# Time-decay cross attention followed by a top-2 mixture-of-experts feed-forward block

A Trainium2 kernel in raw Bass, and a series of changes to it. Each change is traced through the code, then its result is given.

The kernel handles 4096 rows in eight groups of 512, each made of four 128-row tiles, with `over_groups` running six groups in a loop of two turns and the last two unrolled. Scalar computes exponentials, logarithms, Gelu and the float32r high parts of the down and up weights, `n` and `h`, Vector does the statistics, scans, routing and residuals, Pool does the powers and the low parts of the down and up weights and of `h`, and the tensor engine does the transposes and split-precision matmuls. `xs` holds three group slots, so group g is finished while group g + 1 passes through attention and group g + 2 is loaded. The down and up weights arrive once as float32 and are split into high and low float32r parts by `weight_hi` and `weight_lo`. The engines are ordered by hand-written semaphores, most of whose thresholds in the group body are counted from the group index, and `slot_free` hands `xs` slots back to the loads on the `sync` queue.

## The inputs

The reference program's inputs, by name, type and shape:

~~~text
x: float32 [16, 256, 512]
ctx_2048: float32 [16, 256, 512]
g_xattn: float32 [1]
g_ffn: float32 [1]
L0_xattn_time_decay: float32 [512]
L0_xattn_time_first: float32 [512]
L0_ffn_gate_w: float32 [8, 512]
L0_ffn_wd: float32 [8, 128, 512]
L0_ffn_bd: float32 [8, 128]
L0_ffn_wu: float32 [8, 512, 128]
L0_ffn_bu: float32 [8, 512]
L0_ffn_ws_d: float32 [128, 512]
L0_ffn_bs_d: float32 [128]
L0_ffn_ws_u: float32 [512, 128]
L0_ffn_bs_u: float32 [512]
~~~

## The kernel

This version passes the check below.

~~~python
import numpy as np
import concourse.bass as bass
from concourse import mybir
from contextlib import ExitStack
B, T, C = 16, 256, 512
NE, BOT = 8, 128
P = 128
NH = NE + 1
GT = 512
SEQS = GT // T
NG = B * T // GT
NT = GT // P
NC = C // P
XS = 3
GATE = 2 * NC * NE
KB = 3 * NE + 3
SLOT = T + 1
EPS = 1e-5
O_ID = 0
O_BD = O_ID + P
O_TD = O_BD + NH
O_TF = O_TD + NC
O_GX = O_TF + NC
O_GF = O_GX + 1
O_IOTA = O_GF + 1
O_LOROW = O_IOTA + NE
O_HISIGN = O_LOROW + 1
O_SEL = O_HISIGN + 1
O_GW = O_SEL + NE
N_SMALL = O_GW + NC * NE
NW = NH * NC * BOT // C
W_LOADS = 6
PER_LOAD = 2 * NW // W_LOADS
def build(nc, x, ctx, smalls, bias_rows, w_down, w_up, out):
    F32, F32R, U32 = mybir.dt.float32, mybir.dt.float32r, mybir.dt.uint32
    ACT = mybir.ActivationFunctionType
    ALU = mybir.AluOpType
    AX = mybir.AxisListType
    x_d = x.rearrange("(g t p) c -> g t p c", t=NT, p=P)
    ctx_d = ctx.rearrange("(g t p) c -> g t p c", t=NT, p=P)
    out_d = out.rearrange("(g t p) c -> g t p c", t=NT, p=P)
    stack = ExitStack()
    with stack:
        def sb(name, shape, dt=F32):
            return stack.enter_context(nc.sbuf_tensor(name, shape, dt))
        def ps(name, shape):
            return stack.enter_context(nc.psum_tensor(name, shape, F32))
        def sem(name):
            return stack.enter_context(nc.semaphore(name))
        with nc.sbuf_tensor("w_raw", [P, 2 * NW, C], F32) as w_raw:
            pass
        h_hi = sb("h_hi", [P, NH, GT], F32R)
        h_lo = sb("h_lo", [P, NH, GT], F32R)
        wd_hi = sb("wd_hi", [P, GATE + NH * NC * BOT], F32R)
        wd_lo = sb("wd_lo", [P, NH * NC * BOT], F32R)
        wu_hi = sb("wu_hi", [P, NH, C], F32R)
        wu_lo = sb("wu_lo", [P, NH, C], F32R)
        n_hi = sb("n_hi", [P, NC, GT], F32R)
        n_lo = sb("n_lo", [P, NC, GT], F32R)
        xs = sb("xs", [P, XS, NT, C])
        pk = sb("pk", [P, NT, C])
        cv = sb("cv", [P, NT, C])
        nd = sb("nd", [P, NC, 2, SEQS, SLOT])
        gl = sb("gl", [P, 2, GT])
        combT = sb("combT", [KB, GT], F32R)
        bias_r = sb("bias_r", [KB, C], F32R)
        sm = sb("sm", [P, N_SMALL])
        sel = sb("sel", [KB, NE], F32R)
        decay = sb("decay", [P, NC])
        s_old = sb("s_old", [P, NC])
        s_new = sb("s_new", [P, NC])
        tmp4 = sb("tmp4", [P, NC])
        tg = sb("tg", [P, 4])
        bn = sb("bn", [P, NT, 6])
        mv1 = sb("mv1", [P, NT, 2])
        ve1 = sb("ve1", [P, NT])
        rs1 = sb("rs1", [P, NT])
        nm1 = sb("nm1", [P, NT])
        bn2 = sb("bn2", [P, NT, 6])
        mv2 = sb("mv2", [P, NT, 2])
        ve2 = sb("ve2", [P, NT])
        rs2 = sb("rs2", [P, NT])
        nm2 = sb("nm2", [P, NT])
        mhalf = sb("mhalf", [P, NT])
        lg = sb("lg", [P, NT, NE])
        top = sb("top", [P, NT, 8])
        topi = sb("topi", [P, NT, 8], U32)
        gap = sb("gap", [P, NT])
        th = sb("th", [P, NT])
        wt = sb("wt", [P, 2, NT])
        oh = sb("oh", [P, 2, NT, NE])
        comb = sb("comb", [P, NT, KB], F32R)
        down_ps = ps("down_ps", [P, 2, GT])
        up_ps = ps("up_ps", [P, 2, C])
        work_ps = ps("work_ps", [P, 4, C])
        ident = sm[:, O_ID:O_ID + P]
        ident_k = sm[0:2 * NE, O_ID:O_ID + 2 * NE]
        recip = cv
        bias_raw = gl[0:KB, 0, :]
        logit_sb = gl[0:2 * NE, 1, :]
        def w_parts(n):
            if n < NW:
                return wd_hi[:, GATE + n * C:GATE + (n + 1) * C], wd_lo[:, n * C:(n + 1) * C]
            return wu_hi[:, n - NW, :], wu_lo[:, n - NW, :]
        def down_at(i):
            return work_ps[:, 2, :] if i == NH - 1 else down_ps[:, i % 2, :]
        def normed(t):
            return nd[:, t, 1, :, 0:T]
        def normed_cols(t, c):
            s, at = c * P // T, c * P % T
            return nd[:, t, 1, s, at:at + P]
        def y_cols(c, t):
            s, at = t * P // T, t * P % T
            return nd[:, c, 0, s, at:at + P]
        def halves(ap):
            return ap.rearrange("p (s t) -> p s t", s=SEQS)
        small_in = sem("small_in")
        bias_in = sem("bias_in")
        w_in = [sem(f"w_in{n}") for n in range(W_LOADS)]
        x_in = [sem(f"x_in{t}") for t in range(NT)]
        ctx_in = [sem(f"ctx_in{t}") for t in range(NT)]
        slot_free = [sem(f"slot_free{t}") for t in range(NT)]
        w_hi = sem("w_hi")
        w_split = sem("w_split")
        u_split = sem("u_split")
        tanh_done = sem("tanh_done")
        decay_step = sem("decay_step")
        scales_done = sem("scales_done")
        tg_done = sem("tg_done")
        const_step = sem("const_step")
        bn1_step = sem("bn1_step")
        ve1_done = sem("ve1_done")
        rs1_done = sem("rs1_done")
        nm1_done = sem("nm1_done")
        p_done = sem("p_done")
        pv_done = sem("pv_done")
        t_done = sem("t_done")
        sc_done = sem("sc_done")
        scan_done = sem("scan_done")
        nd_done = sem("nd_done")
        ln_done = sem("ln_done")
        r0_done = sem("r0_done")
        dr_done = sem("dr_done")
        r1_done = sem("r1_done")
        y_done = sem("y_done")
        yT_done = sem("yT_done")
        x1_done = sem("x1_done")
        bn2_step = sem("bn2_step")
        ve2_done = sem("ve2_done")
        rs2_done = sem("rs2_done")
        nm2_done = sem("nm2_done")
        hn_done = sem("hn_done")
        hT_done = sem("hT_done")
        n_hi_done = sem("n_hi_done")
        n_lo_done = sem("n_lo_done")
        logit_done = sem("logit_done")
        logit_out = sem("logit_out")
        lgT_done = sem("lgT_done")
        gate_step = sem("gate_step")
        th_done = sem("th_done")
        combT_ps = sem("combT_ps")
        combT_sb = sem("combT_sb")
        cb_done = sem("cb_done")
        down_done = sem("down_done")
        gelu_done = sem("gelu_done")
        mult_done = sem("mult_done")
        h_hi_done = sem("h_hi_done")
        h_lo_done = sem("h_lo_done")
        up_done = sem("up_done")
        fin_done = sem("fin_done")
        GS = 20
        CONSTS = 10
        block = stack.enter_context(nc.Block())
        def early(eng, value):
            if not isinstance(value, int):
                eng.compute_val(value)
            return value
        def over_groups(eng, body):
            with eng.Fori(0, NG // XS) as turn:
                for j in range(XS):
                    body(turn * XS + j, j, True, True)
            body(NG - 2, (NG - 2) % XS, True, False)
            body(NG - 1, (NG - 1) % XS, False, False)
        @block.sync
        def _(sp):
            def load_x(g, slot, t):
                sp.dma_start(xs[:, slot, t, :], x_d[g, t, :, :]).then_inc(x_in[t], 16)
            def load_ctx(g, t):
                sp.dma_start(cv[:, t, :], ctx_d[g, t, :, :]).then_inc(ctx_in[t], 16)
            def load_weights(n):
                w, first = (w_down, 0) if n < W_LOADS // 2 else (w_up, NW)
                at = slice(n * PER_LOAD, (n + 1) * PER_LOAD)
                sp.dma_start(w_raw[:, at, :], w[:, (at.start - first) * C:(at.stop - first) * C]
                             .rearrange("p (n c) -> p n c", c=C)).then_inc(w_in[n], 16)
            for t in range(NT):
                load_x(0, 0, t)
            sp.dma_start(sm[:, :], smalls).then_inc(small_in, 16)
            for t in range(NT):
                load_ctx(0, t)
            sp.dma_start(bias_raw, bias_rows).then_inc(bias_in, 16)
            load_weights(0)
            for t in range(NT):
                sp.wait_ge(bn1_step, t + 1)
                load_x(1, 1, t)
            for n in range(1, W_LOADS):
                load_weights(n)
            for t in range(NT):
                sp.wait_ge(y_done, t + 1)
                load_ctx(1, t)
            for t in range(NT):
                sp.wait_ge(bn1_step, 2 * NT + t + 1)
                sp.sem_inc(slot_free[t], 16)
            def body(g, slot, more, ahead):
                if ahead:
                    free, loaded = early(sp, g * 16 + 16), early(sp, g * 16 + 32)
                    for t in range(NT):
                        sp.wait_ge(slot_free[t], free)
                        sp.wait_ge(x_in[t], loaded)
                        load_x(g + 2, (slot + 2) % XS, t)
                    for t in range(NT):
                        sp.wait_ge(y_done, g * NC + NC + t + 1)
                        load_ctx(g + 2, t)
                for t in range(NT):
                    sp.wait_ge(fin_done, g * NT + t + 1)
                    sp.dma_start(out_d[g, t, :, :], xs[:, slot, t, :]).then_inc(slot_free[t], 16)
            over_groups(sp, body)
            for t in range(NT):
                sp.wait_ge(slot_free[t], NG * 16 + 16)
        @block.tensor
        def _(pe):
            def transpose_chunk(G, c, first=False):
                pe.wait_ge(p_done, G * NT + NT)
                pe.wait_ge(pv_done, G * NT + NT)
                if c < 2 and not first:
                    pe.wait_ge(n_hi_done, G * NT)
                    pe.wait_ge(n_lo_done, G * NT)
                    pe.wait_ge(gate_step, G * GS - GS + 1)
                if c >= 2:
                    pe.wait_ge(nd_done, G * NC + c - 1)
                pair = 2 * (c % 2)
                for s, src in enumerate((cv, pk)):
                    for t in range(NT):
                        last = nc.tensor.transpose(work_ps[:, pair + s, t * P:(t + 1) * P],
                                                   src[:, t, c * P:(c + 1) * P], ident)
                last.then_inc(t_done, 1)
            def transpose_y(G):
                pe.wait_ge(y_done, G * NC + NC)
                pe.wait_ge(gelu_done, G * NH)
                for t in range(NT):
                    for c in range(NC):
                        last = nc.tensor.transpose(work_ps[:, t, c * P:(c + 1) * P], y_cols(c, t), ident)
                    last.then_inc(yT_done, 1)
            def transpose_normed(G, pair):
                for t in (2 * pair, 2 * pair + 1):
                    pe.wait_ge(hn_done, G * NT + t + 1)
                    for c in range(NC):
                        last = nc.tensor.transpose(work_ps[:, t, c * P:(c + 1) * P], normed_cols(t, c), ident)
                    last.then_inc(hT_done, 1)
            def gate(G):
                pe.wait_ge(n_hi_done, G * NT + NT)
                pe.wait_ge(n_lo_done, G * NT + NT)
                k = 0
                for c in range(NC):
                    for n in (n_hi, n_lo):
                        last = nc.tensor.matmul(work_ps[:, 3, :], wd_hi[:, c * 2 * NE:c * 2 * NE + P], n[:, c, :],
                                                start=(k == 0), stop=(k == 2 * NC - 1))
                        k += 1
                last.then_inc(logit_done, 1)
            def transpose_logits(G):
                copied = early(pe, G + 1)
                pe.wait_ge(small_in, 16)
                pe.wait_ge(logit_out, copied)
                for t in range(NT):
                    last = nc.tensor.transpose(work_ps[:, 3, 2 * t * NE:2 * (t + 1) * NE],
                                               logit_sb[:, t * P:(t + 1) * P], ident_k)
                last.then_inc(lgT_done, 1)
            def down(g, i, more, between=None):
                if i == 0:
                    pe.wait_ge(n_hi_done, g * NT + NT)
                    pe.wait_ge(n_lo_done, g * NT + NT)
                if i == NH - 1:
                    if more:
                        pe.wait_ge(nd_done, g * NC + 2 * NC)
                elif i >= 2:
                    pe.wait_ge(gelu_done, g * NH + i - 1)
                k = 0
                for c in range(NC):
                    if c == NC // 2 and between:
                        between()
                    at = (i * NC + c) * BOT
                    for w, at, n in ((wd_hi, GATE + at, n_hi), (wd_hi, GATE + at, n_lo), (wd_lo, at, n_hi)):
                        last = nc.tensor.matmul(down_at(i), w[:, at:at + BOT], n[:, c, :],
                                                start=(k == 0), stop=(k == 3 * NC - 1))
                        k += 1
                last.then_inc(down_done, 1)
            def comb_transpose(g):
                pe.wait_ge(gate_step, g * GS + GS)
                for t in range(NT):
                    last = nc.tensor.transpose(up_ps[0:KB, 1, t * P:(t + 1) * P],
                                               comb[:, t, :].bitcast(F32), ident)
                last.then_inc(combT_ps, 1)
            def comb_spread(g, i):
                if i <= 2:
                    pe.wait_ge(combT_sb, g + 1)
                else:
                    pe.wait_ge(mult_done, g * NH + i - 1)
                nc.tensor.matmul(up_ps[:, (i + 1) % 2, :], sel[:, i - 1:i].to_broadcast([KB, P]), combT[:, :],
                                 start=True, stop=True).then_inc(cb_done, 1)
            def up(g, t, between={}):
                if t == 0:
                    pe.wait_ge(w_split, 2 * NW)
                if t < 2:
                    pe.wait_ge(mult_done, g * NH + NH - 1 + t)
                else:
                    pe.wait_ge(fin_done, g * NT + t - 1)
                cols = slice(t * P, (t + 1) * P)
                nc.tensor.matmul(up_ps[:, t % 2, :], combT[:, cols], bias_r[:, :], start=True, stop=False)
                for i in range(NH):
                    if i in between:
                        between[i]()
                    if t == 0:
                        pe.wait_ge(h_hi_done, g * NH + i + 1)
                        pe.wait_ge(h_lo_done, g * NH + i + 1)
                    for k, (h, w) in enumerate(((h_hi, wu_hi), (h_hi, wu_lo), (h_lo, wu_hi))):
                        last = nc.tensor.matmul(up_ps[:, t % 2, :], h[:, i, cols], w[:, i, :],
                                                start=False, stop=(i == NH - 1 and k == 2))
                last.then_inc(up_done, 1)
            pe.wait_ge(small_in, 16)
            for c in range(NC):
                transpose_chunk(0, c, first=True)
            transpose_y(0)
            transpose_normed(0, 0)
            transpose_normed(0, 1)
            pe.wait_ge(w_split, NW)
            pe.wait_ge(const_step, CONSTS)
            gate(0)
            def body(g, slot, more, ahead):
                down(g, 0, more, lambda: transpose_logits(g))
                if more:
                    transpose_chunk(g + 1, 0)
                down(g, 1, more, lambda: comb_transpose(g))
                comb_spread(g, 1)
                for i in range(2, NH):
                    if more and i in (2, 3, 5):
                        transpose_chunk(g + 1, {2: 1, 3: 2, 5: 3}[i])
                    down(g, i, more)
                    comb_spread(g, i)
                up(g, 0)
                up(g, 1)
                if more:
                    up(g, 2, {4: lambda: transpose_y(g + 1)})
                    up(g, 3, {4: lambda: transpose_normed(g + 1, 0), 6: lambda: transpose_normed(g + 1, 1)})
                    gate(g + 1)
                else:
                    up(g, 2)
                    up(g, 3)
            over_groups(pe, body)
        @block.scalar
        def _(act):
            def exp_k(G, slot, t):
                act.wait_ge(nm1_done, G + 1)
                act.wait_ge(t_done, G * NC)
                nc.scalar.activation(pk[:, t, :], xs[:, slot, t, :], ACT.Exp, bias=nm1[:, t:t + 1],
                                     scale=rs1[:, t:t + 1]).then_inc(p_done, 1)
            def scan_copy(G, c):
                act.wait_ge(t_done, G * NC + c + 1)
                act.wait_ge(hT_done, G * NT)
                pair = 2 * (c % 2)
                nc.scalar.activation(nd[:, c, :, :, 1:SLOT],
                                     work_ps[:, pair:pair + 2, :].rearrange("p k (s t) -> p k s t", s=SEQS),
                                     ACT.Copy, scale=s_old[:, c:c + 1]).then_inc(sc_done, 1)
            def first_reciprocals(G):
                for c in range(NC):
                    act.wait_ge(nd_done, G * NC + c + 1)
                    act.wait_ge(t_done, G * NC + NC)
                    nc.scalar.activation(halves(recip[:, c, :]), nd[:, c, 1, :, 0:T], ACT.Ln).then_inc(ln_done, 1)
                for c in range(NC):
                    act.wait_ge(ln_done, G * NC + c + 1)
                    nc.scalar.activation(recip[:, c, :], recip[:, c, :], ACT.Exp, scale=-1.0).then_inc(r0_done, 1)
            def norm(G, slot, t):
                act.wait_ge(nm2_done, 2 * G + t // 2 + 1)
                act.wait_ge(y_done, G * NC + NC)
                nc.scalar.activation(normed(t), halves(xs[:, slot, t, :]), ACT.Identity, bias=nm2[:, t:t + 1],
                                     scale=rs2[:, t:t + 1]).then_inc(hn_done, 1)
            def norm_hi(G, t):
                act.wait_ge(hT_done, G * NT + t + 1)
                act.wait_ge(down_done, G * NH)
                cols = slice(t * P, (t + 1) * P)
                nc.scalar.activation(n_hi[:, :, cols], work_ps[:, t, :].rearrange("p (c n) -> p c n", c=NC), ACT.Copy).then_inc(n_hi_done, 1)
            def gate_act(G):
                act.wait_ge(logit_done, G + 1)
                nc.scalar.activation(logit_sb, work_ps[0:2 * NE, 3, :], ACT.Copy).then_inc(logit_out, 1)
                act.wait_ge(gate_step, G * GS + 6)
                nc.scalar.activation(th[:, :], gap[:, :], ACT.Tanh, scale=0.5).then_inc(th_done, 1)
            def comb_copy(g):
                act.wait_ge(combT_ps, g + 1)
                nc.scalar.activation(combT[:, :], up_ps[0:KB, 1, :], ACT.Copy).then_inc(combT_sb, 1)
            def gelu(g, i):
                act.wait_ge(down_done, g * NH + i + 1)
                if i == 1:
                    act.wait_ge(lgT_done, g + 1)
                if i >= 2:
                    act.wait_ge(h_lo_done, g * NH + i - 1)
                nc.scalar.activation(gl[:, i % 2, :], down_at(i), ACT.Gelu,
                                     bias=sm[:, O_BD + i:O_BD + i + 1]).then_inc(gelu_done, 1)
            def block_hi(g, i):
                act.wait_ge(w_split, 2 * NW)
                act.wait_ge(mult_done, g * NH + i + 1)
                nc.scalar.activation(h_hi[:, i, :], gl[:, i % 2, :], ACT.Copy).then_inc(h_hi_done, 1)
            def weight_hi(n):
                act.wait_ge(w_in[n // PER_LOAD], 16)
                hi, lo = w_parts(n)
                nc.scalar.activation(hi, w_raw[:, n, :], ACT.Copy).then_inc(w_hi, 1)
            def second_half(G, slot):
                for t in range(NT):
                    norm(G, slot, t)
                for t in range(NT):
                    norm_hi(G, t)
            act.wait_ge(small_in, 16)
            nc.scalar.activation(th[:, 0:2], sm[:, O_GX:O_GX + 2], ACT.Tanh).then_inc(tanh_done, 1)
            nc.scalar.activation(tmp4[:, :], sm[:, O_TD:O_TD + NC], ACT.Exp).then_inc(decay_step, 1)
            act.wait_ge(decay_step, 1)
            nc.scalar.activation(decay[:, :], tmp4[:, :], ACT.Exp, scale=-1.0).then_inc(decay_step, 1)
            act.wait_ge(u_split, 2)
            nc.scalar.activation(s_old[:, :], s_old[:, :], ACT.Exp, scale=-1.0).then_inc(scales_done, 1)
            nc.scalar.activation(s_new[:, :], s_new[:, :], ACT.Exp).then_inc(scales_done, 1)
            for t in range(NT):
                exp_k(0, 0, t)
            act.wait_ge(scales_done, 2)
            for n in range(4):
                weight_hi(n)
            for c in range(NC):
                scan_copy(0, c)
                weight_hi(4 + 2 * c)
                weight_hi(5 + 2 * c)
            weight_hi(12)
            first_reciprocals(0)
            for t in range(NT):
                exp_k(1, 1, t)
            for n in range(13, 2 * NW):
                weight_hi(n)
            second_half(0, 0)
            def body(g, slot, more, ahead):
                gate_act(g)
                gelu(g, 0)
                if more:
                    scan_copy(g + 1, 0)
                comb_copy(g)
                for i in range(1, NH):
                    gelu(g, i)
                    if more and i in (1, 2, 4):
                        scan_copy(g + 1, {1: 1, 2: 2, 4: 3}[i])
                    block_hi(g, i - 1)
                block_hi(g, NH - 1)
                if more:
                    first_reciprocals(g + 1)
                if ahead:
                    for t in range(NT):
                        exp_k(g + 2, (slot + 2) % XS, t)
                if more:
                    second_half(g + 1, (slot + 1) % XS)
            over_groups(act, body)
        @block.vector
        def _(dve):
            V = nc.vector
            def stats1(G, slot):
                for t in range(NT):
                    dve.wait_ge(x_in[t], G * 16 + 16)
                    V.bn_stats(bn[:, t, :], xs[:, slot, t, :]).then_inc(bn1_step, 1)
                measured = early(dve, G * 2 * NT + NT)
                dve.wait_ge(small_in, 16)
                dve.wait_ge(bn1_step, measured)
                for t in range(NT):
                    V.bn_aggr(mv1[:, t, :], bn[:, t, :]).then_inc(bn1_step, 1)
                dve.wait_ge(bn1_step, G * 2 * NT + 2 * NT)
                V.tensor_scalar(ve1[:, :], mv1[:, :, 1], EPS, None, ALU.add).then_inc(ve1_done, 1)
            def shift1(G):
                dve.wait_ge(rs1_done, G + 1)
                dve.wait_ge(p_done, G * NT)
                V.scalar_tensor_tensor(nm1[:, :], mv1[:, :, 0], -1.0, rs1[:, :], ALU.mult,
                                       ALU.mult).then_inc(nm1_done, 1)
            def scan(G, c):
                dve.wait_ge(sc_done, G * NC + c + 1)
                V.tensor_copy(nd[:, c, :, :, 0:1], nd[:, c, :, :, 1:2]).then_inc(scan_done, 1)
                dve.wait_ge(scan_done, G * 5 * NC + 5 * c + 1)
                for k in range(2):
                    for s in range(SEQS):
                        V.tensor_tensor_scan(nd[:, c, k, s, 1:SLOT], decay[:, c:c + 1].to_broadcast([P, T]),
                                             nd[:, c, k, s, 1:SLOT], 0.0, ALU.mult, ALU.add).then_inc(scan_done, 1)
                dve.wait_ge(scan_done, G * 5 * NC + 5 * (c + 1))
                pair = 2 * (c % 2)
                V.scalar_tensor_tensor(nd[:, c, :, :, 0:T],
                                       work_ps[:, pair:pair + 2, :].rearrange("p k (s t) -> p k s t", s=SEQS),
                                       s_new[:, c:c + 1], nd[:, c, :, :, 0:T], ALU.mult,
                                       ALU.add).then_inc(nd_done, 1)
            def quotient(G, c):
                dve.wait_ge(dr_done, G * NC + c + 1)
                V.scalar_tensor_tensor(halves(recip[:, c, :]), nd[:, c, 1, :, 0:T], 2.0, halves(recip[:, c, :]),
                                       ALU.subtract, ALU.mult).then_inc(r1_done, 1)
                dve.wait_ge(r1_done, G * NC + c + 1)
                V.tensor_tensor(nd[:, c, 0, :, 0:T], nd[:, c, 0, :, 0:T], halves(recip[:, c, :]),
                                ALU.mult).then_inc(y_done, 1)
            def residual(G, slot, pair):
                for t in (2 * pair, 2 * pair + 1):
                    dve.wait_ge(yT_done, G * NT + t + 1)
                    V.scalar_tensor_tensor(xs[:, slot, t, :], work_ps[:, t, :], tg[:, 0:1], xs[:, slot, t, :],
                                           ALU.mult, ALU.add).then_inc(x1_done, 1)
            def stats2(G, slot, pair):
                for t in (2 * pair, 2 * pair + 1):
                    dve.wait_ge(x1_done, G * NT + t + 1)
                    V.bn_stats(bn2[:, t, :], xs[:, slot, t, :]).then_inc(bn2_step, 1)
                measured = early(dve, G * 2 * NT + 4 * pair + 2)
                dve.wait_ge(small_in, 16)
                dve.wait_ge(bn2_step, measured)
                for t in (2 * pair, 2 * pair + 1):
                    V.bn_aggr(mv2[:, t, :], bn2[:, t, :]).then_inc(bn2_step, 1)
                dve.wait_ge(bn2_step, G * 2 * NT + 4 * pair + 4)
                at = slice(2 * pair, 2 * pair + 2)
                V.tensor_scalar(ve2[:, at], mv2[:, at, 1], EPS, None, ALU.add).then_inc(ve2_done, 1)
            def shift2(G, pair):
                dve.wait_ge(rs2_done, 2 * G + pair + 1)
                dve.wait_ge(hn_done, G * NT)
                at = slice(2 * pair, 2 * pair + 2)
                V.scalar_tensor_tensor(nm2[:, at], mv2[:, at, 0], -1.0, rs2[:, at], ALU.mult,
                                       ALU.mult).then_inc(nm2_done, 1)
            def norm_lo(G, t):
                dve.wait_ge(n_hi_done, G * NT + t + 1)
                cols = slice(t * P, (t + 1) * P)
                V.tensor_tensor(n_lo[:, :, cols], work_ps[:, t, :].rearrange("p (c n) -> p c n", c=NC), n_hi[:, :, cols].bitcast(F32),
                                ALU.subtract).then_inc(n_lo_done, 1)
            def routing(G):
                base = G * GS
                dve.wait_ge(lgT_done, G + 1)
                V.tensor_reduce(lg[:, :, :], work_ps[:, 3, 0:NT * 2 * NE]
                                .rearrange("p (t k e) -> p t e k", t=NT, k=2), AX.X, ALU.add).then_inc(gate_step, 1)
                summed = early(dve, base + 1)
                dve.wait_ge(small_in, 16)
                dve.wait_ge(gate_step, summed)
                for t in range(NT):
                    V.max(top[:, t, :], lg[:, t, :]).then_inc(gate_step, 1)
                dve.wait_ge(gate_step, base + 5)
                V.tensor_tensor(gap[:, :], top[:, :, 0], top[:, :, 1], ALU.subtract).then_inc(gate_step, 1)
                for t in range(NT):
                    V.max_index(topi[:, t, :], top[:, t, :], lg[:, t, :]).then_inc(gate_step, 1)
                dve.wait_ge(gate_step, base + 10)
                for k in range(2):
                    V.tensor_tensor(oh[:, k, :, :],
                                    sm[:, O_IOTA:O_IOTA + NE].unsqueeze(1).to_broadcast([P, NT, NE]),
                                    topi[:, :, k:k + 1].to_broadcast([P, NT, NE]), ALU.is_equal) \
                        .then_inc(gate_step, 1)
                dve.wait_ge(th_done, G + 1)
                V.tensor_scalar(wt[:, 0, :], th[:, :], tg[:, 2:3], tg[:, 2:3], ALU.mult, ALU.add) \
                    .then_inc(gate_step, 1)
                V.tensor_scalar(wt[:, 1, :], th[:, :], tg[:, 3:4], tg[:, 2:3], ALU.mult, ALU.add) \
                    .then_inc(gate_step, 1)
                dve.wait_ge(gate_step, base + 14)
                for k in range(2):
                    V.tensor_tensor(oh[:, k, :, :], oh[:, k, :, :],
                                    wt[:, k, :].unsqueeze(2).to_broadcast([P, NT, NE]), ALU.mult) \
                        .then_inc(gate_step, 1)
                dve.wait_ge(gate_step, base + 16)
                V.tensor_tensor(lg[:, :, :], oh[:, 0, :, :], oh[:, 1, :, :], ALU.add).then_inc(gate_step, 1)
                dve.wait_ge(gate_step, base + 17)
                dve.wait_ge(combT_ps, G)
                V.tensor_copy(comb[:, :, 0:NE], lg[:, :, :]).then_inc(gate_step, 1)
                V.tensor_copy(comb[:, :, 2 * NE:3 * NE], lg[:, :, :]).then_inc(gate_step, 1)
                dve.wait_ge(gate_step, base + 18)
                V.tensor_tensor(comb[:, :, NE:2 * NE], lg[:, :, :], comb[:, :, 0:NE].bitcast(F32),
                                ALU.subtract).then_inc(gate_step, 1)
            def mult(g, i):
                dve.wait_ge(gelu_done, g * NH + i + 1)
                if i == 0:
                    V.tensor_scalar(gl[:, 0, :], gl[:, 0, :], tg[:, 1:2], None, ALU.mult).then_inc(mult_done, 1)
                else:
                    dve.wait_ge(cb_done, g * NE + i)
                    V.tensor_tensor(gl[:, i % 2, :], up_ps[:, (i + 1) % 2, :], gl[:, i % 2, :],
                                    ALU.mult).then_inc(mult_done, 1)
            def finish(g, slot, t):
                dve.wait_ge(up_done, g * NT + t + 1)
                V.tensor_tensor(xs[:, slot, t, :], up_ps[:, t % 2, :], xs[:, slot, t, :],
                                ALU.add).then_inc(fin_done, 1)
            V.memset(mhalf[:, :], -0.5).then_inc(const_step, 1)
            stats1(0, 0)
            dve.wait_ge(small_in, 16)
            V.tensor_scalar(s_old[:, :], sm[:, O_TF:O_TF + NC], 0.0, None, ALU.max).then_inc(u_split, 1)
            V.tensor_scalar(s_new[:, :], sm[:, O_TF:O_TF + NC], 0.0, None, ALU.min).then_inc(u_split, 1)
            shift1(0)
            for t in range(NT // 2):
                dve.wait_ge(p_done, t + 1)
                dve.wait_ge(ctx_in[t], 16)
                V.tensor_tensor(cv[:, t, :], cv[:, t, :], pk[:, t, :], ALU.mult).then_inc(pv_done, 1)
            dve.wait_ge(tanh_done, 1)
            for k, (col, f) in enumerate(((0, -1.0), (1, 1.0), (1, 0.5), (1, -0.5))):
                V.tensor_scalar(tg[:, k:k + 1], th[:, col:col + 1], f, None, ALU.mult).then_inc(tg_done, 1)
            dve.wait_ge(tg_done, 4)
            for col in (3 * NE, 3 * NE + 2):
                V.tensor_copy(comb[:, :, col], tg[:, 1:2].to_broadcast([P, NT])).then_inc(const_step, 1)
            dve.wait_ge(const_step, 3)
            V.tensor_tensor(comb[:, :, 3 * NE + 1], tg[:, 1:2].to_broadcast([P, NT]),
                            comb[:, :, 3 * NE].bitcast(F32), ALU.subtract).then_inc(const_step, 1)
            V.tensor_copy(sel[:, :], sm[0:KB, O_SEL:O_SEL + NE]).then_inc(const_step, 1)
            gate_w = sm[:, O_GW:O_GW + NC * NE].rearrange("p (c e) -> p c e", c=NC)
            gate_parts = wd_hi[:, 0:GATE].rearrange("p (c k e) -> p c k e", c=NC, k=2)
            V.tensor_copy(gate_parts[:, :, 0, :], gate_w).then_inc(const_step, 1)
            dve.wait_ge(const_step, 6)
            V.tensor_tensor(gate_parts[:, :, 1, :], gate_w, gate_parts[:, :, 0, :].bitcast(F32),
                            ALU.subtract).then_inc(const_step, 1)
            dve.wait_ge(bias_in, 16)
            V.tensor_copy(bias_r[:, :], bias_raw).then_inc(const_step, 1)
            dve.wait_ge(const_step, 8)
            V.tensor_scalar(bias_raw, bias_raw, sm[0:KB, O_LOROW:O_LOROW + 1], None, ALU.mult) \
                .then_inc(const_step, 1)
            dve.wait_ge(const_step, 9)
            V.scalar_tensor_tensor(bias_r[:, :], bias_r[:, :].bitcast(F32), sm[0:KB, O_HISIGN:O_HISIGN + 1],
                                   bias_raw, ALU.mult, ALU.add).then_inc(const_step, 1)
            dve.wait_ge(decay_step, 2)
            dve.wait_ge(scales_done, 2)
            for c in range(NC):
                scan(0, c)
            stats1(1, 1)
            shift1(1)
            for c in range(NC):
                quotient(0, c)
            residual(0, 0, 0)
            stats2(0, 0, 0)
            residual(0, 0, 1)
            shift2(0, 0)
            stats2(0, 0, 1)
            shift2(0, 1)
            for t in range(NT):
                norm_lo(0, t)
            def body(g, slot, more, ahead):
                G, slot1 = g + 1, (slot + 1) % XS
                routing(g)
                mult(g, 0)
                for i in range(1, NH):
                    if more and i in (1, 2, 3, 5):
                        scan(G, {1: 0, 2: 1, 3: 2, 5: 3}[i])
                    mult(g, i)
                    if ahead and i == 3:
                        stats1(g + 2, (slot + 2) % XS)
                    if ahead and i == 5:
                        shift1(g + 2)
                finish(g, slot, 0)
                if more:
                    for c in range(NC):
                        quotient(G, c)
                    residual(G, slot1, 0)
                finish(g, slot, 1)
                if more:
                    stats2(G, slot1, 0)
                    residual(G, slot1, 1)
                    shift2(G, 0)
                    stats2(G, slot1, 1)
                    shift2(G, 1)
                finish(g, slot, 2)
                if more:
                    for t in range(NT):
                        norm_lo(G, t)
                finish(g, slot, 3)
            over_groups(dve, body)
        @block.gpsimd
        def _(pool):
            Q = nc.gpsimd
            def rstd1(G):
                pool.wait_ge(ve1_done, G + 1)
                pool.wait_ge(p_done, G * NT)
                Q.tensor_tensor(rs1[:, :], ve1[:, :], mhalf[:, :], ALU.pow).then_inc(rs1_done, 1)
            def rstd2(G, pair):
                pool.wait_ge(ve2_done, 2 * G + pair + 1)
                pool.wait_ge(hn_done, G * NT)
                at = slice(2 * pair, 2 * pair + 2)
                Q.tensor_tensor(rs2[:, at], ve2[:, at], mhalf[:, at], ALU.pow).then_inc(rs2_done, 1)
            def weigh_ctx(G, t):
                pool.wait_ge(p_done, G * NT + t + 1)
                pool.wait_ge(ctx_in[t], G * 16 + 16)
                Q.tensor_tensor(cv[:, t, :], cv[:, t, :], pk[:, t, :], ALU.mult).then_inc(pv_done, 1)
            def den_times_recip(G, c):
                pool.wait_ge(r0_done, G * NC + c + 1)
                Q.tensor_tensor(nd[:, c, 1, :, 0:T], nd[:, c, 1, :, 0:T], halves(recip[:, c, :]),
                                ALU.mult).then_inc(dr_done, 1)
            def block_lo(g, i):
                pool.wait_ge(h_hi_done, g * NH + i + 1)
                Q.tensor_tensor(h_lo[:, i, :], gl[:, i % 2, :], h_hi[:, i, :].bitcast(F32),
                                ALU.subtract).then_inc(h_lo_done, 1)
            def weight_lo(n):
                pool.wait_ge(w_hi, n + 1)
                hi, lo = w_parts(n)
                Q.tensor_tensor(lo, w_raw[:, n, :], hi.bitcast(F32), ALU.subtract).then_inc(w_split, 1)
            pool.wait_ge(const_step, 1)
            rstd1(0)
            for t in range(NT // 2, NT):
                weigh_ctx(0, t)
            for n in range(13):
                weight_lo(n)
            rstd1(1)
            for c in range(NC):
                den_times_recip(0, c)
            weight_lo(13)
            weight_lo(14)
            weigh_ctx(1, 0)
            rstd2(0, 0)
            weigh_ctx(1, 1)
            rstd2(0, 1)
            weigh_ctx(1, 2)
            weigh_ctx(1, 3)
            for n in range(15, 2 * NW):
                weight_lo(n)
            def body(g, slot, more, ahead):
                for i in range(NH):
                    block_lo(g, i)
                    if i == 4 and ahead:
                        rstd1(g + 2)
                if more:
                    for c in range(NC):
                        den_times_recip(g + 1, c)
                if more:
                    if ahead:
                        weigh_ctx(g + 2, 0)
                        weigh_ctx(g + 2, 1)
                    rstd2(g + 1, 0)
                    rstd2(g + 1, 1)
                    if ahead:
                        weigh_ctx(g + 2, 2)
                        weigh_ctx(g + 2, 3)
            over_groups(pool, body)
def kernel(x, ctx_2048, g_xattn, g_ffn, L0_xattn_time_decay, L0_xattn_time_first, L0_ffn_gate_w, L0_ffn_wd,
           L0_ffn_bd, L0_ffn_wu, L0_ffn_bu, L0_ffn_ws_d, L0_ffn_bs_d, L0_ffn_ws_u, L0_ffn_bs_u):
    import concourse.bacc as bacc
    from concourse.bass_utils import run_bass_kernel_spmd
    def a(v):
        return np.asarray(v)
    wd_all = np.concatenate([a(L0_ffn_ws_d)[None], a(L0_ffn_wd)])
    w_down = np.ascontiguousarray(wd_all.reshape(NH, BOT, NC, P).transpose(3, 0, 2, 1).reshape(P, NH * NC * BOT))
    wu_all = np.concatenate([a(L0_ffn_ws_u)[None], a(L0_ffn_wu)])
    w_up = np.ascontiguousarray(wu_all.transpose(2, 0, 1).reshape(P, NH * C))
    smalls = np.zeros((P, N_SMALL), np.float32)
    smalls[:, O_ID:O_ID + P] = np.eye(P, dtype=np.float32)
    smalls[:, O_BD:O_BD + NH] = np.concatenate([a(L0_ffn_bs_d)[None], a(L0_ffn_bd)]).T
    smalls[:, O_TD:O_TD + NC] = a(L0_xattn_time_decay).reshape(NC, P).T
    smalls[:, O_TF:O_TF + NC] = a(L0_xattn_time_first).reshape(NC, P).T
    smalls[:, O_GX:O_GX + 1] = a(g_xattn)
    smalls[:, O_GF:O_GF + 1] = a(g_ffn)
    smalls[:, O_IOTA:O_IOTA + NE] = np.arange(NE, dtype=np.float32)
    low = list(range(2 * NE, 3 * NE)) + [3 * NE + 2]
    smalls[low, O_LOROW] = 1.0
    smalls[:, O_HISIGN] = 1.0
    smalls[low, O_HISIGN] = -1.0
    for e in range(NE):
        smalls[[e, NE + e], O_SEL + e] = 1.0
    smalls[:, O_GW:] = a(L0_ffn_gate_w).reshape(NE, NC, P).transpose(2, 1, 0).reshape(P, NC * NE)
    bu, bs = a(L0_ffn_bu), a(L0_ffn_bs_u)[None]
    bias_rows = np.concatenate([bu, bu, bu, bs, bs, bs])
    nc = bacc.Bacc("TRN2", target_bir_lowering=False, num_devices=1)
    arrays = {"x": a(x).reshape(B * T, C), "ctx": a(ctx_2048).reshape(B * T, C), "smalls": smalls,
              "bias_rows": bias_rows, "w_down": w_down, "w_up": w_up}
    aps = [nc.dram_tensor(name, v.shape, mybir.dt.from_np(v.dtype), kind="ExternalInput").ap()
           for name, v in arrays.items()]
    out = nc.dram_tensor("out", (B * T, C), mybir.dt.float32, kind="ExternalOutput").ap()
    build(nc, *aps, out)
    r = run_bass_kernel_spmd(nc, [arrays], core_ids=[0])
    return r.results[0]["out"].reshape(B, T, C)
~~~

## The check

Each version is built for the chip and then run in the instruction-level simulator with its race detector on. The run must end, and the outputs must be finite and agree with the reference within bounds. A version can fail by a data race (a PSUM bank conflict among them), a semaphore race, a deadlock, NaN or inf, wrong values, a read of memory that it has not written, or a refusal by the build. The simulator fills memory that was never written with NaN and refuses most reads of bytes that still belong to an earlier tile.

## Change 1, to the kernel above

~~~diff
--- before.py
+++ after.py
@@ -30,7 +30,6 @@
 N_SMALL = O_GW + NC * NE
 NW = NH * NC * BOT // C
 W_LOADS = 6
-PER_LOAD = 2 * NW // W_LOADS
 def build(nc, x, ctx, smalls, bias_rows, w_down, w_up, out):
     F32, F32R, U32 = mybir.dt.float32, mybir.dt.float32r, mybir.dt.uint32
     ACT = mybir.ActivationFunctionType
@@ -47,14 +46,12 @@
             return stack.enter_context(nc.psum_tensor(name, shape, F32))
         def sem(name):
             return stack.enter_context(nc.semaphore(name))
-        with nc.sbuf_tensor("w_raw", [P, 2 * NW, C], F32) as w_raw:
-            pass
-        h_hi = sb("h_hi", [P, NH, GT], F32R)
-        h_lo = sb("h_lo", [P, NH, GT], F32R)
         wd_hi = sb("wd_hi", [P, GATE + NH * NC * BOT], F32R)
         wd_lo = sb("wd_lo", [P, NH * NC * BOT], F32R)
         wu_hi = sb("wu_hi", [P, NH, C], F32R)
         wu_lo = sb("wu_lo", [P, NH, C], F32R)
+        h_hi = sb("h_hi", [P, NH, GT], F32R)
+        h_lo = sb("h_lo", [P, NH, GT], F32R)
         n_hi = sb("n_hi", [P, NC, GT], F32R)
         n_lo = sb("n_lo", [P, NC, GT], F32R)
         xs = sb("xs", [P, XS, NT, C])
@@ -188,10 +185,11 @@
             def load_ctx(g, t):
                 sp.dma_start(cv[:, t, :], ctx_d[g, t, :, :]).then_inc(ctx_in[t], 16)
             def load_weights(n):
-                w, first = (w_down, 0) if n < W_LOADS // 2 else (w_up, NW)
-                at = slice(n * PER_LOAD, (n + 1) * PER_LOAD)
-                sp.dma_start(w_raw[:, at, :], w[:, (at.start - first) * C:(at.stop - first) * C]
-                             .rearrange("p (n c) -> p n c", c=C)).then_inc(w_in[n], 16)
+                w, lo, m = (w_down, wd_lo, n) if n < W_LOADS // 2 else (w_up, wu_lo, n - W_LOADS // 2)
+                lo = lo.rearrange("p e c -> p (e c)") if lo is wu_lo else lo
+                cols = slice(m * per_load, (m + 1) * per_load)
+                sp.dma_start(lo[:, cols], w[:, cols].bitcast(F32R)).then_inc(w_in[n], 16)
+            per_load = 2 * NW * C // W_LOADS
             for t in range(NT):
                 load_x(0, 0, t)
             sp.dma_start(sm[:, :], smalls).then_inc(small_in, 16)
@@ -200,16 +198,14 @@
             sp.dma_start(bias_raw, bias_rows).then_inc(bias_in, 16)
             load_weights(0)
             for t in range(NT):
-                sp.wait_ge(bn1_step, t + 1)
                 load_x(1, 1, t)
             for n in range(1, W_LOADS):
                 load_weights(n)
             for t in range(NT):
+                sp.sem_inc(slot_free[t], 16)
+            for t in range(NT):
                 sp.wait_ge(y_done, t + 1)
                 load_ctx(1, t)
-            for t in range(NT):
-                sp.wait_ge(bn1_step, 2 * NT + t + 1)
-                sp.sem_inc(slot_free[t], 16)
             def body(g, slot, more, ahead):
                 if ahead:
                     free, loaded = early(sp, g * 16 + 16), early(sp, g * 16 + 32)
@@ -404,13 +400,12 @@
                 nc.scalar.activation(gl[:, i % 2, :], down_at(i), ACT.Gelu,
                                      bias=sm[:, O_BD + i:O_BD + i + 1]).then_inc(gelu_done, 1)
             def block_hi(g, i):
-                act.wait_ge(w_split, 2 * NW)
                 act.wait_ge(mult_done, g * NH + i + 1)
                 nc.scalar.activation(h_hi[:, i, :], gl[:, i % 2, :], ACT.Copy).then_inc(h_hi_done, 1)
             def weight_hi(n):
-                act.wait_ge(w_in[n // PER_LOAD], 16)
-                hi, lo = w_parts(n)
-                nc.scalar.activation(hi, w_raw[:, n, :], ACT.Copy).then_inc(w_hi, 1)
+                act.wait_ge(w_in[n * W_LOADS // (2 * NW)], 16)
+                hi, raw = w_parts(n)
+                nc.scalar.activation(hi, raw.bitcast(F32), ACT.Copy).then_inc(w_hi, 1)
             def second_half(G, slot):
                 for t in range(NT):
                     norm(G, slot, t)
@@ -468,7 +463,7 @@
                     dve.wait_ge(x_in[t], G * 16 + 16)
                     V.bn_stats(bn[:, t, :], xs[:, slot, t, :]).then_inc(bn1_step, 1)
                 measured = early(dve, G * 2 * NT + NT)
-                dve.wait_ge(small_in, 16)
+                dve.wait_ge(x_in[0], 16)
                 dve.wait_ge(bn1_step, measured)
                 for t in range(NT):
                     V.bn_aggr(mv1[:, t, :], bn[:, t, :]).then_inc(bn1_step, 1)
@@ -510,7 +505,7 @@
                     dve.wait_ge(x1_done, G * NT + t + 1)
                     V.bn_stats(bn2[:, t, :], xs[:, slot, t, :]).then_inc(bn2_step, 1)
                 measured = early(dve, G * 2 * NT + 4 * pair + 2)
-                dve.wait_ge(small_in, 16)
+                dve.wait_ge(x_in[0], 16)
                 dve.wait_ge(bn2_step, measured)
                 for t in (2 * pair, 2 * pair + 1):
                     V.bn_aggr(mv2[:, t, :], bn2[:, t, :]).then_inc(bn2_step, 1)
@@ -534,7 +529,7 @@
                 V.tensor_reduce(lg[:, :, :], work_ps[:, 3, 0:NT * 2 * NE]
                                 .rearrange("p (t k e) -> p t e k", t=NT, k=2), AX.X, ALU.add).then_inc(gate_step, 1)
                 summed = early(dve, base + 1)
-                dve.wait_ge(small_in, 16)
+                dve.wait_ge(x_in[0], 16)
                 dve.wait_ge(gate_step, summed)
                 for t in range(NT):
                     V.max(top[:, t, :], lg[:, t, :]).then_inc(gate_step, 1)
@@ -686,7 +681,7 @@
             def weight_lo(n):
                 pool.wait_ge(w_hi, n + 1)
                 hi, lo = w_parts(n)
-                Q.tensor_tensor(lo, w_raw[:, n, :], hi.bitcast(F32), ALU.subtract).then_inc(w_split, 1)
+                Q.tensor_tensor(lo, lo.bitcast(F32), hi.bitcast(F32), ALU.subtract).then_inc(w_split, 1)
             pool.wait_ge(const_step, 1)
             rstd1(0)
             for t in range(NT // 2, NT):
~~~

The change drops `w_raw`, loads the raw weights straight into `wd_lo` and `wu_lo` to be split in place, removes several waits around the first `xs` loads, and retargets three `small_in` waits. Two things are to be checked: whether the build accepts the `F32R` DMA into `lo` from the `sync` queue, and whether `x_in[t]` at 16 proves that group 0's tile has landed.

`wd_lo` and `wu_lo` are declared with `F32R`, and `load_weights` now issues `sp.dma_start(lo[:, cols], w[:, cols].bitcast(F32R))` on the `sync` queue, so both sides carry float32r. The Trainium skill, "DMA: Bandwidth & Descriptors", states that a float32r source is read as float32, so a float32r destination always casts, and that a casting DMA is allowed only from GpSimd, which the build enforces. Equal dtypes therefore do not make this a plain copy. The first call, `load_weights(0)` into `wd_lo`, is refused.

The second place is broken too. `load_x(0, 0, t)` and `load_x(1, 1, t)` each add 16 to `x_in[t]`, and no wait on the `sync` queue stands between them. With both in flight, sixteen engine increments can be a mix from the two tiles, so `dve.wait_ge(x_in[t], G * 16 + 16)` with `G` at 0 does not prove that group 0's tile has landed. That fault needs a running kernel, and the refusal comes while the program is still being built.

Verdict: the build refuses it.

Result: the version was refused by the build.

~~~text
ValueError: only gpsimd can initiate dmas that cast (dtypes that differ, or float32r to float32r), but attempted to cast in_=AP(tensor=DRamTensorHandle(name='w_down', shape=VecI64([128, 4608]), dtype=dt.float32r, base_partition=0, manual_sbuf_range=None, manual_base_name=None, donated_from=None), offset=0, ap=[[4608, 128], [1, 1536]], const_val=None, runtime_checks=(), dep_tracking_offset=None) to out=AP(tensor=SBTensorHandle(name='wd_lo', shape=VecI64([128, 4608]), dtype=dt.float32r, base_partition=0, manual_sbuf_range=None, manual_base_name=None, donated_from=None), offset=0, ap=[[4608, 128], [1, 1536]], const_val=None, runtime_checks=(), dep_tracking_offset=None)
  line 755, in kernel: build(nc, *aps, out)
  line 181, in build: @block.sync
  line 199, in _: load_weights(0)
[cut]
~~~

## Change 2, to the kernel above

~~~diff
--- before.py
+++ after.py
@@ -205,11 +205,10 @@
             for n in range(1, W_LOADS):
                 load_weights(n)
             for t in range(NT):
+                sp.sem_inc(slot_free[t], 16)
+            for t in range(NT):
                 sp.wait_ge(y_done, t + 1)
                 load_ctx(1, t)
-            for t in range(NT):
-                sp.wait_ge(bn1_step, 2 * NT + t + 1)
-                sp.sem_inc(slot_free[t], 16)
             def body(g, slot, more, ahead):
                 if ahead:
                     free, loaded = early(sp, g * 16 + 16), early(sp, g * 16 + 32)
@@ -468,7 +467,7 @@
                     dve.wait_ge(x_in[t], G * 16 + 16)
                     V.bn_stats(bn[:, t, :], xs[:, slot, t, :]).then_inc(bn1_step, 1)
                 measured = early(dve, G * 2 * NT + NT)
-                dve.wait_ge(small_in, 16)
+                dve.wait_ge(x_in[0], 16)
                 dve.wait_ge(bn1_step, measured)
                 for t in range(NT):
                     V.bn_aggr(mv1[:, t, :], bn[:, t, :]).then_inc(bn1_step, 1)
@@ -510,7 +509,7 @@
                     dve.wait_ge(x1_done, G * NT + t + 1)
                     V.bn_stats(bn2[:, t, :], xs[:, slot, t, :]).then_inc(bn2_step, 1)
                 measured = early(dve, G * 2 * NT + 4 * pair + 2)
-                dve.wait_ge(small_in, 16)
+                dve.wait_ge(x_in[0], 16)
                 dve.wait_ge(bn2_step, measured)
                 for t in (2 * pair, 2 * pair + 1):
                     V.bn_aggr(mv2[:, t, :], bn2[:, t, :]).then_inc(bn2_step, 1)
@@ -534,7 +533,7 @@
                 V.tensor_reduce(lg[:, :, :], work_ps[:, 3, 0:NT * 2 * NE]
                                 .rearrange("p (t k e) -> p t e k", t=NT, k=2), AX.X, ALU.add).then_inc(gate_step, 1)
                 summed = early(dve, base + 1)
-                dve.wait_ge(small_in, 16)
+                dve.wait_ge(x_in[0], 16)
                 dve.wait_ge(gate_step, summed)
                 for t in range(NT):
                     V.max(top[:, t, :], lg[:, t, :]).then_inc(gate_step, 1)
~~~

The change credits `slot_free` before the `y_done` waits and without the `bn1_step` waits, and makes `stats1`, `stats2` and `routing` wait on `x_in[0]` instead of `small_in`. Two things are to be checked: whether `load_x` for group 2 stays ordered after the earlier loads counted on `x_in[t]`, and whether every Vector read of `sm` still follows a wait on `small_in`.

In `body(0)`, `load_x(2, 2, t)` stands behind `slot_free[t]` at 16 and `x_in[t]` at 32. Groups 0 and 1 are the only earlier loads on `x_in[t]`, 16 each, so 32 means that both have landed in full. The Vector waits for 32 are in `stats1(1, 1)`, which precedes `quotient(0, c)` on the FIFO Vector queue. The `sync` queue passes `sp.wait_ge(y_done, t + 1)` for all four quotients before `body(0)`, so group 2's increments follow those waits. The early credit frees `xs` slot 2, which holds nothing yet; at g = 1, 32 on `slot_free[t]` includes group 0's store.

`stats1` and `stats2` read `xs`, `bn`, `mv1`, `bn2` and `mv2`, never `sm`. Vector still runs `dve.wait_ge(small_in, 16)` after `stats1(0, 0)`, directly before `s_old` reads `sm`, and `routing` comes later on that queue. The new wait repeats a value: `stats1(0, 0)` opens with `x_in[0]` at 16, and `load_x(1, 1, 0)` waits for the `bn1_step` increment behind it.

Verdict: it passes the check.

Result: the version passed the check.

## Change 3, on top of change 2

~~~diff
--- before.py
+++ after.py
@@ -29,8 +29,8 @@
 O_GW = O_SEL + NE
 N_SMALL = O_GW + NC * NE
 NW = NH * NC * BOT // C
-W_LOADS = 6
-PER_LOAD = 2 * NW // W_LOADS
+PLACE = [0, 1, 2, 3, 4, 5, 6, 8, 4, 5, 6, 8, 7, 4, 5, 6, 8, 7]
+PLACES = 9
 def build(nc, x, ctx, smalls, bias_rows, w_down, w_up, out):
     F32, F32R, U32 = mybir.dt.float32, mybir.dt.float32r, mybir.dt.uint32
     ACT = mybir.ActivationFunctionType
@@ -47,14 +47,12 @@
             return stack.enter_context(nc.psum_tensor(name, shape, F32))
         def sem(name):
             return stack.enter_context(nc.semaphore(name))
-        with nc.sbuf_tensor("w_raw", [P, 2 * NW, C], F32) as w_raw:
-            pass
-        h_hi = sb("h_hi", [P, NH, GT], F32R)
-        h_lo = sb("h_lo", [P, NH, GT], F32R)
         wd_hi = sb("wd_hi", [P, GATE + NH * NC * BOT], F32R)
         wd_lo = sb("wd_lo", [P, NH * NC * BOT], F32R)
         wu_hi = sb("wu_hi", [P, NH, C], F32R)
         wu_lo = sb("wu_lo", [P, NH, C], F32R)
+        h_hi = sb("h_hi", [P, NH, GT], F32R)
+        h_lo = sb("h_lo", [P, NH, GT], F32R)
         n_hi = sb("n_hi", [P, NC, GT], F32R)
         n_lo = sb("n_lo", [P, NC, GT], F32R)
         xs = sb("xs", [P, XS, NT, C])
@@ -96,12 +94,11 @@
         ident = sm[:, O_ID:O_ID + P]
         ident_k = sm[0:2 * NE, O_ID:O_ID + 2 * NE]
         recip = cv
-        bias_raw = gl[0:KB, 0, :]
+        bias_raw = xs[0:KB, 2, NT - 1, :]
         logit_sb = gl[0:2 * NE, 1, :]
-        def w_parts(n):
-            if n < NW:
-                return wd_hi[:, GATE + n * C:GATE + (n + 1) * C], wd_lo[:, n * C:(n + 1) * C]
-            return wu_hi[:, n - NW, :], wu_lo[:, n - NW, :]
+        def stage(n):
+            place = PLACE[n]
+            return gl[:, 0, :] if place == 2 * NT else xs[:, 1 + place // NT, place % NT, :]
         def down_at(i):
             return work_ps[:, 2, :] if i == NH - 1 else down_ps[:, i % 2, :]
         def normed(t):
@@ -116,7 +113,7 @@
             return ap.rearrange("p (s t) -> p s t", s=SEQS)
         small_in = sem("small_in")
         bias_in = sem("bias_in")
-        w_in = [sem(f"w_in{n}") for n in range(W_LOADS)]
+        w_in = [sem(f"w_in{n}") for n in range(PLACES)]
         x_in = [sem(f"x_in{t}") for t in range(NT)]
         ctx_in = [sem(f"ctx_in{t}") for t in range(NT)]
         slot_free = [sem(f"slot_free{t}") for t in range(NT)]
@@ -188,27 +185,33 @@
             def load_ctx(g, t):
                 sp.dma_start(cv[:, t, :], ctx_d[g, t, :, :]).then_inc(ctx_in[t], 16)
             def load_weights(n):
-                w, first = (w_down, 0) if n < W_LOADS // 2 else (w_up, NW)
-                at = slice(n * PER_LOAD, (n + 1) * PER_LOAD)
-                sp.dma_start(w_raw[:, at, :], w[:, (at.start - first) * C:(at.stop - first) * C]
-                             .rearrange("p (n c) -> p n c", c=C)).then_inc(w_in[n], 16)
+                if PLACE[n] in PLACE[:n]:
+                    sp.wait_ge(w_split, n - PLACE[n - 1::-1].index(PLACE[n]))
+                if PLACE[n] == 2 * NT - 1:
+                    sp.wait_ge(const_step, CONSTS)
+                src = w_down[:, n * C:(n + 1) * C] if n < NW else w_up[:, (n - NW) * C:(n - NW + 1) * C]
+                sp.dma_start(stage(n), src).then_inc(w_in[PLACE[n]], 16)
             for t in range(NT):
                 load_x(0, 0, t)
             sp.dma_start(sm[:, :], smalls).then_inc(small_in, 16)
             for t in range(NT):
                 load_ctx(0, t)
             sp.dma_start(bias_raw, bias_rows).then_inc(bias_in, 16)
-            load_weights(0)
-            for t in range(NT):
-                sp.wait_ge(bn1_step, t + 1)
+            for n in range(NW - 1):
+                load_weights(n)
+            for t in range(NT):
+                sp.wait_ge(w_split, t + 1)
                 load_x(1, 1, t)
-            for n in range(1, W_LOADS):
+            for n in range(NW - 1, 2 * NW - 5):
                 load_weights(n)
-            for t in range(NT):
-                sp.sem_inc(slot_free[t], 16)
+            for n in range(2 * NW - 5, 2 * NW):
+                load_weights(n)
             for t in range(NT):
                 sp.wait_ge(y_done, t + 1)
                 load_ctx(1, t)
+            sp.wait_ge(w_split, 2 * NW)
+            for t in range(NT):
+                sp.sem_inc(slot_free[t], 16)
             def body(g, slot, more, ahead):
                 if ahead:
                     free, loaded = early(sp, g * 16 + 16), early(sp, g * 16 + 32)
@@ -396,6 +399,8 @@
                 nc.scalar.activation(combT[:, :], up_ps[0:KB, 1, :], ACT.Copy).then_inc(combT_sb, 1)
             def gelu(g, i):
                 act.wait_ge(down_done, g * NH + i + 1)
+                if i == 0:
+                    act.wait_ge(w_split, 2 * NW)
                 if i == 1:
                     act.wait_ge(lgT_done, g + 1)
                 if i >= 2:
@@ -403,13 +408,12 @@
                 nc.scalar.activation(gl[:, i % 2, :], down_at(i), ACT.Gelu,
                                      bias=sm[:, O_BD + i:O_BD + i + 1]).then_inc(gelu_done, 1)
             def block_hi(g, i):
-                act.wait_ge(w_split, 2 * NW)
                 act.wait_ge(mult_done, g * NH + i + 1)
                 nc.scalar.activation(h_hi[:, i, :], gl[:, i % 2, :], ACT.Copy).then_inc(h_hi_done, 1)
             def weight_hi(n):
-                act.wait_ge(w_in[n // PER_LOAD], 16)
-                hi, lo = w_parts(n)
-                nc.scalar.activation(hi, w_raw[:, n, :], ACT.Copy).then_inc(w_hi, 1)
+                act.wait_ge(w_in[PLACE[n]], 16 * PLACE[:n + 1].count(PLACE[n]))
+                dst = wd_hi[:, GATE + n * C:GATE + (n + 1) * C] if n < NW else wu_hi[:, n - NW, :]
+                nc.scalar.activation(dst, stage(n), ACT.Copy).then_inc(w_hi, 1)
             def second_half(G, slot):
                 for t in range(NT):
                     norm(G, slot, t)
@@ -684,8 +688,10 @@
                                 ALU.subtract).then_inc(h_lo_done, 1)
             def weight_lo(n):
                 pool.wait_ge(w_hi, n + 1)
-                hi, lo = w_parts(n)
-                Q.tensor_tensor(lo, w_raw[:, n, :], hi.bitcast(F32), ALU.subtract).then_inc(w_split, 1)
+                at, m = n * C, n - NW
+                lo = wd_lo[:, at:at + C] if n < NW else wu_lo[:, m, :]
+                hi = wd_hi[:, GATE + at:GATE + at + C] if n < NW else wu_hi[:, m, :]
+                Q.tensor_tensor(lo, stage(n), hi.bitcast(F32), ALU.subtract).then_inc(w_split, 1)
             pool.wait_ge(const_step, 1)
             rstd1(0)
             for t in range(NT // 2, NT):
~~~

The change replaces `w_raw` with nine staging places in `xs` slots 1 and 2 and `gl[:, 0, :]`, reused according to `PLACE`, and moves `bias_raw` into `xs`. Two things are to be checked: whether every write into a place follows the last read of its earlier contents, and whether the `w_split` and `const_step` waits on the `sync` queue can all be met without a cycle.

A load into a used place waits for `w_split` at the previous user's index plus one: `PLACE[13]` is 4, last used by 8, so the wait is 9. Pool runs `weight_lo` in order of n, each behind `weight_hi(n)` through `w_hi`, so both readers are covered. `load_x(1, 1, t)` waits for the split of place t; Pool reached it past `rstd1(0)`, hence after the `x_in` waits of `stats1(0, 0)`. Place 7 overlays `bias_raw`, and loads 12 and 17 wait for `const_step` at 10, whose tenth increment is the last read of `bias_raw`. The `slot_free` credits and `gelu(g, 0)` wait for all 18 splits.

Loads 0 to 7 wait for nothing. Loads 8 to 11 ask for 5 to 8 splits and loads 13 to 17 for 9 to 13, always splits of earlier loads. The ten `const_step` increments precede `scan(0, c)` on Vector and need no `load_weights` call. On Scalar, `weight_hi(4)` to `weight_hi(12)` stand behind `scan_copy(0, c)`, which waits for transposes and earlier scans and for no later weight load. Pool issues thirteen splits before `rstd1(1)`, as many as load 17 asks for, so every load goes out and the `sync` queue reaches the `y_done` waits. All that the last five splits need from the `sync` queue, the last of it `load_ctx(1, t)`, is issued before the wait for `w_split` at `2 * NW`.

Verdict: it passes the check.

Result: the version passed the check.

## Change 4, on top of change 3

~~~diff
--- before.py
+++ after.py
@@ -608,6 +608,10 @@
             dve.wait_ge(const_step, 6)
             V.tensor_tensor(gate_parts[:, :, 1, :], gate_w, gate_parts[:, :, 0, :].bitcast(F32),
                             ALU.subtract).then_inc(const_step, 1)
+            dve.wait_ge(decay_step, 2)
+            dve.wait_ge(scales_done, 2)
+            for c in range(NC):
+                scan(0, c)
             dve.wait_ge(bias_in, 16)
             V.tensor_copy(bias_r[:, :], bias_raw).then_inc(const_step, 1)
             dve.wait_ge(const_step, 8)
@@ -616,10 +620,6 @@
             dve.wait_ge(const_step, 9)
             V.scalar_tensor_tensor(bias_r[:, :], bias_r[:, :].bitcast(F32), sm[0:KB, O_HISIGN:O_HISIGN + 1],
                                    bias_raw, ALU.mult, ALU.add).then_inc(const_step, 1)
-            dve.wait_ge(decay_step, 2)
-            dve.wait_ge(scales_done, 2)
-            for c in range(NC):
-                scan(0, c)
             stats1(1, 1)
             shift1(1)
             for c in range(NC):
@@ -696,9 +696,11 @@
             rstd1(0)
             for t in range(NT // 2, NT):
                 weigh_ctx(0, t)
-            for n in range(13):
+            for n in range(9):
                 weight_lo(n)
             rstd1(1)
+            for n in range(9, 13):
+                weight_lo(n)
             for c in range(NC):
                 den_times_recip(0, c)
             weight_lo(13)
~~~

The change moves the `scan(0, c)` calls ahead of the bias preparation on the Vector queue and moves `rstd1(1)` from after `weight_lo(12)` to after `weight_lo(8)`. Two things are to be checked: whether `scan(0, c)` can finish while `load_weights(12)` waits for `const_step` to reach `CONSTS`, and whether `ve1_done` can reach 2 with only nine `weight_lo` calls issued.

Vector now raises `const_step` to 7, runs the four scans, and then adds the last three increments. `scan(0, 3)` needs `sc_done` at 4, that is `scan_copy(0, 3)`. Scalar issues it after `weight_hi(9)` and before `weight_hi(10)`, so of the weight loads it needs 0 to 9 only. Load 8 waits for `w_split` at 5 and load 9 for 6, and both stand ahead of load 12 on the `sync` queue. The transposes behind `t_done` need `p_done` and `pv_done`, which need no weight load, and `nd_done` at 2 at most, which needs `scan_copy(0, 1)` behind `weight_hi(5)`. The scans finish, the bias steps then wait for `bias_in` and for one another, `const_step` reaches 10, and load 12 goes out.

`rstd1(1)` waits for `ve1_done` at 2, raised by `stats1(1, 1)` after the scans and the bias steps. Its `x_in[t]` at 32 comes from `load_x(1, 1, t)`, which asks for `w_split` at most 4. The largest count asked for before that point is the 6 for load 9. Nine calls supply it, and `weight_lo(8)` needs `weight_hi(8)`, which Scalar reaches after `scan_copy(0, 2)`. Pool therefore passes `rstd1(1)` and continues with `weight_lo(9)`.

Verdict: it passes the check.

Result: the version passed the check.
